# Ordering between the Scalar and Vector engines when they split a transposed embedding field out of the PSUM ring (DLRM pairwise-interaction tower, raw Bass)

A Trainium2 kernel in raw Bass, reviewed for correctness before it was run.

## The reference

~~~python
import numpy as np
import jax
import jax.numpy as jnp
def _softmax(x, axis=-1):
    return jax.nn.softmax(x, axis=axis)
def _gelu(x):
    return jax.nn.gelu(x, approximate=True)
def _silu(x):
    return jax.nn.silu(x)
def _sigmoid(x):
    return jax.nn.sigmoid(x)
def _layernorm(x, axis=-1, eps=1e-05):
    m = jnp.mean(x, axis=axis, keepdims=True)
    v = jnp.var(x, axis=axis, keepdims=True)
    return (x - m) / jnp.sqrt(v + eps)
def _scatter_add(tgt, idx, src, axis=0):
    return tgt.at[idx].add(src)
def _segment_sum(src, seg, n):
    return jax.ops.segment_sum(src, seg, n)
kernel_name = 'mk_dlrm_tower_d1_rec_r8_d90431'
def setup_inputs(seed: int=0):
    np.random.seed(seed)
    _w = jnp.asarray
    def _rec_inputs():
        import jax
        import jax.numpy as jnp
        _tk = jax.random.key(seed)
        dense_ctx = jax.random.normal(jax.random.fold_in(_tk, 190), (1024, 16), jnp.float32)
        ids = jnp.stack([jax.random.randint(jax.random.fold_in(_tk, 200 + f), (1024,), 0, v, jnp.int32) for f, v in enumerate([125000, 1000, 125000, 12500, 125000, 12500, 1250, 1000, 12500, 1000, 12500, 1000, 12500, 1250, 1250, 12500, 12500, 1000, 12500, 1250, 1250, 1000, 1250, 1250, 1250, 1250, 1000, 1000, 1000, 1000, 1000, 1000])], axis=1)
        tbl_0 = 0.05 * jax.random.normal(jax.random.fold_in(_tk, 500 + 0), (125000, 64), jnp.float32)
        tbl_1 = 0.05 * jax.random.normal(jax.random.fold_in(_tk, 500 + 1), (1000, 64), jnp.float32)
        tbl_2 = 0.05 * jax.random.normal(jax.random.fold_in(_tk, 500 + 2), (125000, 64), jnp.float32)
        tbl_3 = 0.05 * jax.random.normal(jax.random.fold_in(_tk, 500 + 3), (12500, 64), jnp.float32)
        tbl_4 = 0.05 * jax.random.normal(jax.random.fold_in(_tk, 500 + 4), (125000, 64), jnp.float32)
        tbl_5 = 0.05 * jax.random.normal(jax.random.fold_in(_tk, 500 + 5), (12500, 64), jnp.float32)
        tbl_6 = 0.05 * jax.random.normal(jax.random.fold_in(_tk, 500 + 6), (1250, 64), jnp.float32)
        tbl_7 = 0.05 * jax.random.normal(jax.random.fold_in(_tk, 500 + 7), (1000, 64), jnp.float32)
        tbl_8 = 0.05 * jax.random.normal(jax.random.fold_in(_tk, 500 + 8), (12500, 64), jnp.float32)
        tbl_9 = 0.05 * jax.random.normal(jax.random.fold_in(_tk, 500 + 9), (1000, 64), jnp.float32)
        tbl_10 = 0.05 * jax.random.normal(jax.random.fold_in(_tk, 500 + 10), (12500, 64), jnp.float32)
        tbl_11 = 0.05 * jax.random.normal(jax.random.fold_in(_tk, 500 + 11), (1000, 64), jnp.float32)
        tbl_12 = 0.05 * jax.random.normal(jax.random.fold_in(_tk, 500 + 12), (12500, 64), jnp.float32)
        tbl_13 = 0.05 * jax.random.normal(jax.random.fold_in(_tk, 500 + 13), (1250, 64), jnp.float32)
        tbl_14 = 0.05 * jax.random.normal(jax.random.fold_in(_tk, 500 + 14), (1250, 64), jnp.float32)
        tbl_15 = 0.05 * jax.random.normal(jax.random.fold_in(_tk, 500 + 15), (12500, 64), jnp.float32)
        tbl_16 = 0.05 * jax.random.normal(jax.random.fold_in(_tk, 500 + 16), (12500, 64), jnp.float32)
        tbl_17 = 0.05 * jax.random.normal(jax.random.fold_in(_tk, 500 + 17), (1000, 64), jnp.float32)
        tbl_18 = 0.05 * jax.random.normal(jax.random.fold_in(_tk, 500 + 18), (12500, 64), jnp.float32)
        tbl_19 = 0.05 * jax.random.normal(jax.random.fold_in(_tk, 500 + 19), (1250, 64), jnp.float32)
        tbl_20 = 0.05 * jax.random.normal(jax.random.fold_in(_tk, 500 + 20), (1250, 64), jnp.float32)
        tbl_21 = 0.05 * jax.random.normal(jax.random.fold_in(_tk, 500 + 21), (1000, 64), jnp.float32)
        tbl_22 = 0.05 * jax.random.normal(jax.random.fold_in(_tk, 500 + 22), (1250, 64), jnp.float32)
        tbl_23 = 0.05 * jax.random.normal(jax.random.fold_in(_tk, 500 + 23), (1250, 64), jnp.float32)
        tbl_24 = 0.05 * jax.random.normal(jax.random.fold_in(_tk, 500 + 24), (1250, 64), jnp.float32)
        tbl_25 = 0.05 * jax.random.normal(jax.random.fold_in(_tk, 500 + 25), (1250, 64), jnp.float32)
        tbl_26 = 0.05 * jax.random.normal(jax.random.fold_in(_tk, 500 + 26), (1000, 64), jnp.float32)
        tbl_27 = 0.05 * jax.random.normal(jax.random.fold_in(_tk, 500 + 27), (1000, 64), jnp.float32)
        tbl_28 = 0.05 * jax.random.normal(jax.random.fold_in(_tk, 500 + 28), (1000, 64), jnp.float32)
        tbl_29 = 0.05 * jax.random.normal(jax.random.fold_in(_tk, 500 + 29), (1000, 64), jnp.float32)
        tbl_30 = 0.05 * jax.random.normal(jax.random.fold_in(_tk, 500 + 30), (1000, 64), jnp.float32)
        tbl_31 = 0.05 * jax.random.normal(jax.random.fold_in(_tk, 500 + 31), (1000, 64), jnp.float32)
        _rk = jax.random.fold_in(_tk, 7)
        W_top1 = 0.0441942 * jax.random.normal(jax.random.fold_in(_tk, 801), (512, 512), jnp.float32)
        W_top2 = 0.0441942 * jax.random.normal(jax.random.fold_in(_tk, 802), (512, 256), jnp.float32)
        W_top3 = 0.0625 * jax.random.normal(jax.random.fold_in(_tk, 803), (256, 1), jnp.float32)
        b_top1 = jnp.zeros((512,), jnp.float32)
        b_top2 = jnp.zeros((256,), jnp.float32)
        return (dense_ctx, ids, tbl_0, tbl_1, tbl_2, tbl_3, tbl_4, tbl_5, tbl_6, tbl_7, tbl_8, tbl_9, tbl_10, tbl_11, tbl_12, tbl_13, tbl_14, tbl_15, tbl_16, tbl_17, tbl_18, tbl_19, tbl_20, tbl_21, tbl_22, tbl_23, tbl_24, tbl_25, tbl_26, tbl_27, tbl_28, tbl_29, tbl_30, tbl_31, W_top1, b_top1, W_top2, b_top2, W_top3)
    dense_ctx, ids, tbl_0, tbl_1, tbl_2, tbl_3, tbl_4, tbl_5, tbl_6, tbl_7, tbl_8, tbl_9, tbl_10, tbl_11, tbl_12, tbl_13, tbl_14, tbl_15, tbl_16, tbl_17, tbl_18, tbl_19, tbl_20, tbl_21, tbl_22, tbl_23, tbl_24, tbl_25, tbl_26, tbl_27, tbl_28, tbl_29, tbl_30, tbl_31, W_top1, b_top1, W_top2, b_top2, W_top3 = _rec_inputs()
    def _L0_rec_setup():
        import jax, jax.numpy as jnp
        import numpy as np
        key = jax.random.key(seed)
        k1, k2 = jax.random.split(key)
        B, F, D = (512, 32, 64)
        P = F * (F - 1) // 2
        x = jax.random.normal(k1, (B, F, D), dtype=jnp.float32)
        W = jax.random.normal(k2, (P, D, D), dtype=jnp.float32) * (1.0 / np.sqrt(D))
        return {'x': x, 'W': W}
    _L0_rec_all = _L0_rec_setup()
    _L0_rec_in = {k: v for k, v in _L0_rec_all.items() if k in ('W',)}
    del _L0_rec_all
    return {'dense_ctx': dense_ctx, 'ids': ids, 'tbl_0': tbl_0, 'tbl_1': tbl_1, 'tbl_2': tbl_2, 'tbl_3': tbl_3, 'tbl_4': tbl_4, 'tbl_5': tbl_5, 'tbl_6': tbl_6, 'tbl_7': tbl_7, 'tbl_8': tbl_8, 'tbl_9': tbl_9, 'tbl_10': tbl_10, 'tbl_11': tbl_11, 'tbl_12': tbl_12, 'tbl_13': tbl_13, 'tbl_14': tbl_14, 'tbl_15': tbl_15, 'tbl_16': tbl_16, 'tbl_17': tbl_17, 'tbl_18': tbl_18, 'tbl_19': tbl_19, 'tbl_20': tbl_20, 'tbl_21': tbl_21, 'tbl_22': tbl_22, 'tbl_23': tbl_23, 'tbl_24': tbl_24, 'tbl_25': tbl_25, 'tbl_26': tbl_26, 'tbl_27': tbl_27, 'tbl_28': tbl_28, 'tbl_29': tbl_29, 'tbl_30': tbl_30, 'tbl_31': tbl_31, 'W_top1': W_top1, 'b_top1': b_top1, 'W_top2': W_top2, 'b_top2': b_top2, 'W_top3': W_top3, 'L0_rec_W': _L0_rec_in['W']}
def reference(dense_ctx, ids, tbl_0, tbl_1, tbl_2, tbl_3, tbl_4, tbl_5, tbl_6, tbl_7, tbl_8, tbl_9, tbl_10, tbl_11, tbl_12, tbl_13, tbl_14, tbl_15, tbl_16, tbl_17, tbl_18, tbl_19, tbl_20, tbl_21, tbl_22, tbl_23, tbl_24, tbl_25, tbl_26, tbl_27, tbl_28, tbl_29, tbl_30, tbl_31, W_top1, b_top1, W_top2, b_top2, W_top3, L0_rec_W):
    import jax
    import jax.numpy as jnp
    def _L0_rec_ref(x, W):
        import jax, jax.numpy as jnp
        import numpy as np
        F = x.shape[1]
        idx_i, idx_j = np.triu_indices(F, k=1)
        xi = x[:, idx_i, :]
        xj = x[:, idx_j, :]
        left = jnp.einsum('bpd,pde->bpe', xi, W)
        out = jnp.sum(left * xj, axis=-1)
        return out
    e = jnp.stack([tbl_0[ids[:, 0]], tbl_1[ids[:, 1]], tbl_2[ids[:, 2]], tbl_3[ids[:, 3]], tbl_4[ids[:, 4]], tbl_5[ids[:, 5]], tbl_6[ids[:, 6]], tbl_7[ids[:, 7]], tbl_8[ids[:, 8]], tbl_9[ids[:, 9]], tbl_10[ids[:, 10]], tbl_11[ids[:, 11]], tbl_12[ids[:, 12]], tbl_13[ids[:, 13]], tbl_14[ids[:, 14]], tbl_15[ids[:, 15]], tbl_16[ids[:, 16]], tbl_17[ids[:, 17]], tbl_18[ids[:, 18]], tbl_19[ids[:, 19]], tbl_20[ids[:, 20]], tbl_21[ids[:, 21]], tbl_22[ids[:, 22]], tbl_23[ids[:, 23]], tbl_24[ids[:, 24]], tbl_25[ids[:, 25]], tbl_26[ids[:, 26]], tbl_27[ids[:, 27]], tbl_28[ids[:, 28]], tbl_29[ids[:, 29]], tbl_30[ids[:, 30]], tbl_31[ids[:, 31]]], axis=1)
    z = _L0_rec_ref(e, L0_rec_W)
    z = z.reshape(z.shape[0], -1)
    h = jnp.concatenate([z, dense_ctx], axis=1)
    h = jnp.maximum(h @ W_top1 + b_top1, 0.0)
    h = jnp.maximum(h @ W_top2 + b_top2, 0.0)
    y = h @ W_top3
    return y
_drawn_inputs = setup_inputs
def setup_inputs(seed=0):
    import zlib
    import numpy as np
    out = dict(_drawn_inputs(seed))
    spreads = {'b_top1': (0.0, 0.1), 'b_top2': (0.0, 0.1)}
    factors = {}
    for name, (base, spread) in spreads.items():
        noise = np.random.default_rng([zlib.crc32(name.encode()), seed]).standard_normal(out[name].shape)
        drawn = base * np.exp(spread * noise) if base else spread * noise
        out[name] = jnp.asarray(drawn.astype(out[name].dtype))
    for name, factor in factors.items():
        out[name] = (out[name] * factor).astype(out[name].dtype)
    return out
~~~

## The kernel before

This version failed with a data race:

~~~text
PsumBankConflict: PSUM bank conflict (core 0): DVE READ(ring) and the earlier Activation READ(ring) both use PSUM bank 0, partitions 64-95, and nothing orders them: the earlier instruction is Activation instruction #5 and engine DVE is only synchronized with Activation instructions through #4. Two engines may not access one 2048-byte PSUM bank within the same 32-partition quadrant at the same time, reads included and whether or not their bytes overlap (here partitions 64-127 on Activation and 0-127 on DVE): the bank is one single-ported RAM per partition and the hardware does not arbitrate. On trn2 the NEFF runs to completion and NRT reports TRAINIUM_NC_ERROR_TYPE_PSUM_COLLISION (NRT_EXEC_COMPLETED_WITH_ERR, code 1004), a colliding read can return corrupted data and a colliding Activation or DVE write is mostly dropped; measured for every pairing of a PE write, an Activation read or write and a DVE read or write in one block, clean across quadrants and across banks. Order the two with a semaphore wait, or put them on different banks. (neuron-cc's scheduler fences such pairs, in a pass concourse does not run; Tile serializes the accesses to each PSUM bank.)
Prior Instruction I-4624 : ACT TensorCopy out=[dt.float32@xT_set+1063936:[[16384, 64], [1, 1024]]] in=[dt.float32@ring_set+196608:[[3072, 64], [1, 1024]]]  update:S[x_ready]++1
[cut]
~~~

~~~python
import concourse.bass as bass
from concourse import mybir
from contextlib import ExitStack
FP32 = mybir.dt.float32
INT32 = mybir.dt.int32
ALU = mybir.AluOpType
ACT = mybir.ActivationFunctionType
FP32R = mybir.dt.float32r
BATCH, FIELDS, DIM, DENSE = 1024, 32, 64, 16
PAIRS = FIELDS * (FIELDS - 1) // 2
HID1, HID2 = 512, 256
PART = 128
HALF = 512
HALVES = BATCH // HALF
TILES = BATCH // PART
LEVELS = FIELDS // 2
KT = 4
O1, O2 = HID1 // PART, HID2 // PART
TURNS = [[(i, m) for m in range((i + 1) // 2, LEVELS)] for i in reversed(range(FIELDS))]
FIRST = [sum(len(t) for t in TURNS[:n]) for n in range(FIELDS + 1)]
BLOCKS = [b for t in TURNS for b in t]
NB = len(BLOCKS)
GROUP = 4
GROUPS = NB // GROUP
GROUPS_PER_KT = GROUPS // KT
CHUNK = 4
LAG = 2
AHEAD = 4
LRING, PRING, ROWRING, XRING, RAWRING = 3, 5, 5, 3, 3
def pair_row(i, j):
    return i * (2 * FIELDS - i - 1) // 2 + j - i - 1
def chunks(n):
    return (len(TURNS[n]) + CHUNK - 1) // CHUNK
CHUNKS_BEFORE = [sum(chunks(k) for k in range(n)) for n in range(FIELDS + 1)]
def prepares_after(n, k):
    return n + 1 < FIELDS and k == max(0, len(TURNS[n]) - AHEAD)
def ring_uses():
    u, of_field, of_block = 2, [0, 1], []
    for n, turn in enumerate(TURNS):
        for k in range(len(turn)):
            of_block.append(u)
            u += 1
            if prepares_after(n, k) and n + 1 > 1:
                of_field.append(u)
                u += 1
    return of_field, of_block, u
FIELD_USE, BLOCK_USE, TOP_USE = ring_uses()
USER = {**{u: ("field", n) for n, u in enumerate(FIELD_USE)}, **{u: ("block", b) for b, u in enumerate(BLOCK_USE)}}
def group_after(b):
    done = b - LAG
    return done // GROUP if done >= 0 and done % GROUP == GROUP - 1 else None
def groups_left():
    return [g for g in range(GROUPS) if GROUP * g + GROUP - 1 + LAG >= NB]
def place(b):
    g = b // GROUP
    return g // GROUPS_PER_KT, 32 * (b % GROUP) + 2 * (g % GROUPS_PER_KT)
def top1_runs(n):
    runs = {}
    for b in range(FIRST[n], FIRST[n + 1]):
        i, m = BLOCKS[b]
        part, at = place(b)
        for two in range(2):
            if 2 * m + two > i:
                runs.setdefault((part, b % GROUP, two), []).append((at + two, pair_row(i, 2 * m + two)))
    return [(part, *rows[0], len(rows)) for (part, _, _), rows in runs.items()]
def build(nc, dense_ctx, ids, tables, W_top1, b_top1, W_top2, b_top2, W_top3, W, y):
    ctx = ExitStack()
    with ctx:
        def sb(name, shape, dt=FP32):
            return ctx.enter_context(nc.sbuf_tensor(name, shape, dt))
        def sem(name):
            return ctx.enter_context(nc.semaphore(name))
        ids_sb = sb("ids_sb", [PART, TILES, FIELDS], INT32)
        dense_sb = sb("dense_sb", [PART, TILES, DENSE])
        rows = sb("rows", [PART, ROWRING, TILES, 2, DIM])
        xT = sb("xT", [PART, LEVELS, BATCH])
        xsplit = sb("xsplit", [PART, XRING, 2, BATCH], FP32R)
        wraw = sb("wraw", [PART, RAWRING, LEVELS * PART])
        wsplit = sb("wsplit", [PART, 2, LEVELS * PART], FP32R)
        prod = sb("prod", [PART, PRING, BATCH])
        w1 = sb("w1", [PART, KT, HID1])
        w1d = sb("w1d", [DENSE, HID1])
        w2 = sb("w2", [PART, O1, HID2])
        w3 = sb("w3", [PART, O2])
        b1 = sb("b1", [PART, O1])
        b2 = sb("b2", [PART, O2])
        zT = sb("zT", [PART, KT, BATCH])
        denseT = sb("denseT", [DENSE, BATCH])
        ident = sb("ident", [PART, PART])
        pick = sb("pick", [PART, 62])
        h1T, h2T = xT[:, 0:O1, :], xT[:, O1:O1 + O2, :]
        ysb = xT[0:1, O1 + O2, :]
        ring = ctx.enter_context(nc.psum_tensor("ring", [PART, LRING, HALVES, HALF], FP32))
        zacc = ctx.enter_context(nc.psum_tensor("zacc", [PART, HALVES, HALF], FP32))
        ids_in = sem("ids_in")
        dense_in = sem("dense_in")
        consts_in = sem("consts_in")
        w1_in = sem("w1_in")
        w1_zeroed = sem("w1_zeroed")
        pads_zeroed = sem("pads_zeroed")
        w_in = [sem(f"w_in{r}") for r in range(RAWRING)]
        w_high = sem("w_high")
        w_low = sem("w_low")
        rows_in = [sem(f"rows_in{r}") for r in range(ROWRING)]
        ident_zeroed = sem("ident_zeroed")
        ident_made = sem("ident_made")
        pick_zeroed = sem("pick_zeroed")
        pick_made = sem("pick_made")
        rows_twice = sem("rows_twice")
        x_transposed = sem("x_transposed")
        x_high = sem("x_high")
        x_low = sem("x_low")
        x_ready = sem("x_ready")
        dense_transposed = sem("dense_transposed")
        dense_ready = sem("dense_ready")
        left_ready = sem("left_ready")
        prod_ready = sem("prod_ready")
        groups_summed = sem("groups_summed")
        z_ready = sem("z_ready")
        h1_summed = sem("h1_summed")
        h1_ready = sem("h1_ready")
        h2_summed = sem("h2_summed")
        h2_ready = sem("h2_ready")
        y_summed = sem("y_summed")
        y_ready = sem("y_ready")
        y_out = sem("y_out")
        W1_DMAS = sum(len(top1_runs(n)) for n in range(FIELDS))
        block = ctx.enter_context(nc.Block())
        @block.sync
        def _(sp):
            sp.dma_start(ids_sb[:, :, :], ids.rearrange("(t p) f -> p t f", p=PART)).then_inc(ids_in, 16)
            for n in range(1, FIELDS):
                i = FIELDS - 1 - n
                at = DIM * (1 - i % 2)
                if n - RAWRING >= 1:
                    sp.wait_ge(w_low, CHUNKS_BEFORE[n - RAWRING + 1])
                for two in range(2):
                    sp.dma_start(
                        wraw[DIM * two:DIM * two + DIM, n % RAWRING, at:at + n * DIM].rearrange("d (p e) -> d p e", e=DIM),
                        W[pair_row(i, i + 1):pair_row(i, i + 1) + n, :, :].rearrange("p d e -> d p e"),
                    ).then_inc(w_in[n % RAWRING], 16)
                if n == 1:
                    sp.dma_start(dense_sb[:, :, :], dense_ctx.rearrange("(t p) k -> p t k", p=PART)).then_inc(dense_in, 16)
                    sp.wait_ge(w1_zeroed, 1)
                for part, partition, row, count in top1_runs(n):
                    sp.dma_start(w1[partition:partition + 2 * (count - 1) + 1:2, part, :],
                                 W_top1[row:row + 2 * GROUP * (count - 1) + 1:2 * GROUP, :]).then_inc(w1_in, 16)
            sp.dma_start(w1d[:, :], W_top1[PAIRS:PAIRS + DENSE, :]).then_inc(consts_in, 16)
            sp.dma_start(w2[:, :, :], W_top2.rearrange("(k p) n -> p k n", p=PART)).then_inc(consts_in, 16)
            sp.dma_start(w3[:, :], W_top3.rearrange("(k p) n -> p (k n)", p=PART),
                         allow_slow_non_contiguous=True).then_inc(consts_in, 16)
            sp.dma_start(b1[:, :], b_top1.rearrange("(k p) -> p k", p=PART),
                         allow_slow_non_contiguous=True).then_inc(consts_in, 16)
            sp.dma_start(b2[:, :], b_top2.rearrange("(k p) -> p k", p=PART),
                         allow_slow_non_contiguous=True).then_inc(consts_in, 16)
            sp.wait_ge(y_ready, 1)
            sp.dma_start(y.rearrange("b n -> n b"), ysb).then_inc(y_out, 16)
            sp.wait_ge(y_out, 16)
        @block.gpsimd
        def _(pool):
            nc.gpsimd.memset(ident[:, :], 0.0).then_inc(ident_zeroed, 1)
            pool.wait_ge(ident_zeroed, 1)
            nc.gpsimd.affine_select(out=ident[:, :], in_=ident[:, :], compare_op=ALU.not_equal, fill=1.0,
                                    base=0, pattern=[[-1, PART]], channel_multiplier=1).then_inc(ident_made, 1)
            pool.wait_ge(ids_in, 16)
            for n in range(FIELDS):
                f = FIELDS - 1 - n
                if n >= ROWRING:
                    pool.wait_ge(x_transposed, n - ROWRING + 1)
                for t in range(TILES):
                    nc.gpsimd.indirect_dma_start(
                        rows[:, n % ROWRING, t, 0, :], None, tables[f][:, :],
                        bass.IndirectOffsetOnAxis(ap=ids_sb[:, t, f:f + 1], axis=0),
                    ).then_inc(rows_in[n % ROWRING], 16)
        @block.tensor
        def _(pe):
            def wait_ring(u):
                if u < LRING:
                    return
                kind, k = USER[u - LRING]
                if kind == "block":
                    pe.wait_ge(prod_ready, k + 1)
                else:
                    pe.wait_ge(x_low, k + 1)
                    pe.wait_ge(x_ready, k + 1)
            def transpose_field(n):
                u = FIELD_USE[n]
                pe.wait_ge(rows_twice, n + 1)
                wait_ring(u)
                for t in range(TILES):
                    at = PART * (t % (TILES // HALVES))
                    last = nc.tensor.transpose(ring[:, u % LRING, t // (TILES // HALVES), at:at + PART],
                                               rows[:, n % ROWRING, t, :, :].rearrange("p a d -> p (a d)"), ident[:, :])
                last.then_inc(x_transposed, 1)
            def sum_group(g):
                part, k = g // GROUPS_PER_KT, g % GROUPS_PER_KT
                pe.wait_ge(prod_ready, GROUP * g + GROUP)
                if k == 0 and part > 0:
                    pe.wait_ge(z_ready, part)
                for h in range(HALVES):
                    for q in range(GROUP):
                        last = nc.tensor.matmul(zacc[32 * q:32 * q + 32, h, :], pick[:, 30 - 2 * k:62 - 2 * k],
                                                prod[:, (GROUP * g + q) % PRING, HALF * h:HALF * h + HALF],
                                                start=(k == 0), stop=(k == GROUPS_PER_KT - 1), skip_group_check=True)
                last.then_inc(groups_summed, 1)
            pe.wait_ge(ident_made, 1)
            pe.wait_ge(dense_in, 16)
            for t in range(TILES):
                at = PART * (t % (TILES // HALVES))
                last = nc.tensor.transpose(zacc[0:DENSE, t // (TILES // HALVES), at:at + PART], dense_sb[:, t, :], ident[:, :])
            last.then_inc(dense_transposed, 1)
            transpose_field(0)
            transpose_field(1)
            pe.wait_ge(dense_ready, 1)
            pe.wait_ge(pads_zeroed, 1)
            pe.wait_ge(pick_made, 2)
            for n, turn in enumerate(TURNS):
                if turn:
                    pe.wait_ge(x_low, n + 1)
                for k in range(len(turn)):
                    b = FIRST[n] + k
                    u = BLOCK_USE[b]
                    if k % CHUNK == 0:
                        pe.wait_ge(w_low, CHUNKS_BEFORE[n] + k // CHUNK + 1)
                    wait_ring(u)
                    for part in range(2):
                        for h in range(HALVES):
                            last = nc.tensor.matmul(ring[:, u % LRING, h, :], wsplit[:, n % 2, PART * k:PART * k + PART],
                                                    xsplit[:, n % XRING, 1 - part, HALF * h:HALF * h + HALF],
                                                    start=(part == 0), stop=(part == 1))
                    last.then_inc(left_ready, 1)
                    if prepares_after(n, k) and n + 1 > 1:
                        transpose_field(n + 1)
                    g = group_after(b)
                    if g is not None:
                        sum_group(g)
            for g in groups_left():
                sum_group(g)
            pe.wait_ge(prod_ready, NB)
            pe.wait_ge(w1_in, 16 * W1_DMAS)
            pe.wait_ge(consts_in, 16 * 5)
            for o in range(O1):
                cols = slice(PART * o, PART * o + PART)
                if o >= LRING:
                    pe.wait_ge(h1_ready, o - LRING + 1)
                for h in range(HALVES):
                    at = slice(HALF * h, HALF * h + HALF)
                    nc.tensor.matmul(ring[:, o % LRING, h, :], w1d[:, cols], denseT[:, at], start=True, stop=False)
                    for k in range(KT):
                        if o == 0 and h == 0:
                            pe.wait_ge(z_ready, k + 1)
                        last = nc.tensor.matmul(ring[:, o % LRING, h, :], w1[:, k, cols], zT[:, k, at],
                                                start=False, stop=(k == KT - 1))
                last.then_inc(h1_summed, 1)
            for o in range(O2):
                for h in range(HALVES):
                    for k in range(O1):
                        if o == 0 and h == 0:
                            pe.wait_ge(h1_ready, max(k, 1) + 1)
                        last = nc.tensor.matmul(ring[:, (O1 + o) % LRING, h, :], w2[:, k, PART * o:PART * o + PART],
                                                h1T[:, k, HALF * h:HALF * h + HALF], start=(k == 0), stop=(k == O1 - 1))
                last.then_inc(h2_summed, 1)
            for k in range(O2):
                pe.wait_ge(h2_ready, k + 1)
                for h in range(HALVES):
                    last = nc.tensor.matmul(ring[0:1, (O1 + O2) % LRING, h, :], w3[:, k:k + 1],
                                            h2T[:, k, HALF * h:HALF * h + HALF], start=(k == 0), stop=(k == O2 - 1))
            last.then_inc(y_summed, 1)
        @block.vector
        def _(dve):
            nc.vector.memset(pick[:, :], 0.0).then_inc(pick_zeroed, 1)
            nc.vector.memset(wsplit[:, 1, 0:DIM].bitcast(FP32), 0.0).then_inc(pads_zeroed, 1)
            nc.vector.memset(w1[:, :, :], 0.0).then_inc(w1_zeroed, 1)
            dve.wait_ge(pick_zeroed, 1)
            nc.vector.memset(pick[0:DIM, 30:31], 1.0).then_inc(pick_made, 1)
            nc.vector.memset(pick[DIM:PART, 31:32], 1.0).then_inc(pick_made, 1)
            def weights_low(n, c):
                dve.wait_ge(w_high, n)
                i = FIELDS - 1 - n
                first = DIM * (1 - i % 2) if c == 0 else PART * CHUNK * c
                cols = slice(first, PART * min(len(TURNS[n]), CHUNK * (c + 1)))
                nc.vector.tensor_tensor(wsplit[DIM:PART, n % 2, cols], wraw[DIM:PART, n % RAWRING, cols],
                                        wsplit[DIM:PART, n % 2, cols].bitcast(FP32), ALU.subtract).then_inc(w_low, 1)
            def field_low(n):
                dve.wait_ge(x_high, n + 1)
                u = FIELD_USE[n]
                nc.vector.tensor_tensor(xsplit[:, n % XRING, 1, :], ring[:, u % LRING, :, :].rearrange("p h c -> p (h c)"),
                                        xsplit[:, n % XRING, 0, :].bitcast(FP32), ALU.subtract).then_inc(x_low, 1)
            weights_low(1, 0)
            field_low(0)
            field_low(1)
            for n, turn in enumerate(TURNS):
                for k, (i, m) in enumerate(turn):
                    b = FIRST[n] + k
                    u = BLOCK_USE[b]
                    dve.wait_ge(left_ready, b + 1)
                    if k == 0:
                        dve.wait_ge(x_ready, n + 1)
                    if b >= PRING:
                        dve.wait_ge(groups_summed, (b - PRING) // GROUP + 1)
                    nc.vector.tensor_tensor(prod[:, b % PRING, :], ring[:, u % LRING, :, :].rearrange("p h c -> p (h c)"),
                                            xT[:, m, :], ALU.mult).then_inc(prod_ready, 1)
                    if n + 1 < FIELDS:
                        for c in range(chunks(n + 1)):
                            if k == min(CHUNK * c, len(turn) - 1):
                                weights_low(n + 1, c)
                    if n + 1 < FIELDS and n + 1 > 1 and k == min(max(0, len(turn) - AHEAD) + 1, len(turn) - 1):
                        field_low(n + 1)
        @block.scalar
        def _(act):
            def copy_rows(n):
                act.wait_ge(rows_in[n % ROWRING], 16 * TILES * (n // ROWRING + 1))
                nc.scalar.copy(rows[:, n % ROWRING, :, 1, :], rows[:, n % ROWRING, :, 0, :]).then_inc(rows_twice, 1)
            def copy_field(n):
                u = FIELD_USE[n]
                act.wait_ge(x_transposed, n + 1)
                if n >= XRING:
                    act.wait_ge(left_ready, FIRST[n - XRING + 1])
                flat = ring[:, u % LRING, :, :].rearrange("p h c -> p (h c)")
                nc.scalar.copy(xsplit[:, n % XRING, 0, :], flat).then_inc(x_high, 1)
                f = FIELDS - 1 - n
                half = slice(DIM * (f % 2), DIM * (f % 2) + DIM)
                nc.scalar.copy(xT[half, f // 2, :], flat[half, :]).then_inc(x_ready, 1)
            def weights_high(n):
                i = FIELDS - 1 - n
                act.wait_ge(w_in[n % RAWRING], 32 * ((n - 1) // RAWRING + 1 if n % RAWRING else n // RAWRING))
                if n > 2:
                    act.wait_ge(left_ready, FIRST[n - 1])
                cols = slice(DIM * (1 - i % 2), PART * len(TURNS[n]))
                nc.scalar.copy(wsplit[:, n % 2, cols], wraw[:, n % RAWRING, cols]).then_inc(w_high, 1)
            def copy_part(g):
                part = g // GROUPS_PER_KT
                act.wait_ge(groups_summed, g + 1)
                nc.scalar.copy(zT[:, part, :], zacc[:, :, :].rearrange("p h c -> p (h c)")).then_inc(z_ready, 1)
            weights_high(1)
            act.wait_ge(dense_transposed, 1)
            nc.scalar.copy(denseT[:, :], zacc[0:DENSE, :, :].rearrange("p h c -> p (h c)")).then_inc(dense_ready, 1)
            copy_rows(0)
            copy_field(0)
            copy_rows(1)
            copy_field(1)
            for n, turn in enumerate(TURNS):
                if turn and n + 1 < FIELDS:
                    weights_high(n + 1)
                    copy_rows(n + 1)
                for k in range(len(turn)):
                    if prepares_after(n, k) and n + 1 > 1:
                        copy_field(n + 1)
                    g = group_after(FIRST[n] + k)
                    if g is not None and g % GROUPS_PER_KT == GROUPS_PER_KT - 1:
                        copy_part(g)
            copy_part(GROUPS - 1)
            act.wait_ge(consts_in, 16 * 5)
            for o in range(O1):
                act.wait_ge(h1_summed, o + 1)
                nc.scalar.activation(h1T[:, o, :], ring[:, o % LRING, :, :].rearrange("p h c -> p (h c)"), ACT.Relu,
                                     bias=b1[:, o:o + 1]).then_inc(h1_ready, 1)
            for o in range(O2):
                act.wait_ge(h2_summed, o + 1)
                nc.scalar.activation(h2T[:, o, :], ring[:, (O1 + o) % LRING, :, :].rearrange("p h c -> p (h c)"), ACT.Relu,
                                     bias=b2[:, o:o + 1]).then_inc(h2_ready, 1)
            act.wait_ge(y_summed, 1)
            nc.scalar.copy(ysb, ring[0:1, (O1 + O2) % LRING, :, :].rearrange("p h c -> p (h c)")).then_inc(y_ready, 1)
TABLES = [f"tbl_{f}" for f in range(FIELDS)]
INPUTS = ["dense_ctx", "ids", *TABLES, "W_top1", "b_top1", "W_top2", "b_top2", "W_top3", "L0_rec_W"]
def kernel(**inputs):
    import numpy as np
    import concourse.bacc as bacc
    from concourse.bass_utils import run_bass_kernel_spmd
    nc = bacc.Bacc("TRN2", target_bir_lowering=False, num_devices=1)
    arrays, aps = {}, {}
    for name in INPUTS:
        a = np.ascontiguousarray(inputs[name])
        arrays[f"in_{name}"] = a
        aps[name] = nc.dram_tensor(f"in_{name}", a.shape, mybir.dt.from_np(a.dtype), kind="ExternalInput").ap()
    y = nc.dram_tensor("out_y", (BATCH, 1), FP32, kind="ExternalOutput").ap()
    build(nc, aps["dense_ctx"], aps["ids"], [aps[t] for t in TABLES], aps["W_top1"], aps["b_top1"],
          aps["W_top2"], aps["b_top2"], aps["W_top3"], aps["L0_rec_W"], y)
    r = run_bass_kernel_spmd(nc, [arrays], core_ids=[0])
    return r.results[0]["out_y"]
~~~

## The change

Each gathered field is transposed into a slot of the PSUM `ring`. The Scalar engine copies it from there into the rounded high part of `xsplit` and into `xT`, and the Vector engine subtracts the high part to form the low part. The change makes `field_low` wait for the Scalar engine's second read of the slot, through `x_ready`, as well as for the high part. The two engines then never read the same PSUM banks at the same time, and the rest of the pipeline keeps its schedule.

~~~diff
--- before.py
+++ after.py
@@ -282,8 +282,9 @@
                 nc.vector.tensor_tensor(wsplit[DIM:PART, n % 2, cols], wraw[DIM:PART, n % RAWRING, cols],
                                         wsplit[DIM:PART, n % 2, cols].bitcast(FP32), ALU.subtract).then_inc(w_low, 1)
             def field_low(n):
                 dve.wait_ge(x_high, n + 1)
+                dve.wait_ge(x_ready, n + 1)
                 u = FIELD_USE[n]
                 nc.vector.tensor_tensor(xsplit[:, n % XRING, 1, :], ring[:, u % LRING, :, :].rearrange("p h c -> p (h c)"),
                                         xsplit[:, n % XRING, 0, :].bitcast(FP32), ALU.subtract).then_inc(x_low, 1)
             weights_low(1, 0)
~~~

## The check

The check is the build for the chip, then a run in the instruction-level simulator with its race detector on. The run must end, and the outputs must be finite and agree with the reference within bounds. The ways it can end:

A. it passes
B. a data race: two accesses to the same memory (SBUF, PSUM or DRAM) that nothing orders, a PSUM bank conflict among them
C. a semaphore race: a wait that different increments can meet, or an increment or clear that is not ordered with a wait and can change what the wait sees
D. deadlock or hang: instructions wait on each other for ever, whether the build finds the cycle, the simulator stops, or the run times out
E. NaN or inf turns up in an output or on the way
F. wrong values: finite, but they differ from the reference by more than the check allows
G. a read of memory that was never written or still holds another tile's data, or an access out of bounds
H. the build refuses the kernel: no space, an operand or instruction that the hardware rules do not allow, or a check of the builder such as low-precision accumulation
I. the chip stops the program with an error

## The review, before the run

**The reported conflict.** `copy_field(n)` reads the slot twice on ACT. The `xsplit` copy increments `x_high`, and the `xT` copy increments `x_ready`. `field_low(n)` now has `dve.wait_ge(x_ready, n + 1)`. Only ACT increments `x_ready`, once per field and in order, so n+1 means the second read of field n is complete. ACT has no wait between the two copies, so the new wait adds no edge to an engine that waits on DVE. It cannot close a cycle that the `x_high` wait did not already have.

**Other users of the ring banks.** A slot is two whole banks. Before PE rewrites use u, `wait_ring(u)` waits for use u-3: `prod_ready` for a block, `x_low` and `x_ready` for a field. The readers then follow PE through `left_ready` or `x_transposed`. An ACT field read after a DVE block read in the same slot is ordered DVE, `prod_ready`, PE, `x_transposed`, ACT. The reverse case passes through `x_ready` and `left_ready`.

**Tail reuse of the ring.** h1 o=3 reuses slot 0 after `h1_ready` 1. h2 uses slots 1 and 2 after `h1_ready` 2 and later 3 and 4. y uses slot 0 after 4. All are safe.

**zacc.** Only PE and ACT touch it. `dense_ready` precedes the first group, and `z_ready` ≥ part precedes each part's `start`. The four column groups sit in different quadrants, so each `start` clears only its own written-bits. All 128 partitions are written before `copy_part`.

**Deadlock, the place of least trust.** The uses run F0 F1 B0 F2 B1 F3 B2 F4 B3 B4 F5 B5.
- B3 (u=8) waits on F3, whose `field_low` runs after B1.
- F4 (u=7) waits on B1.
- B5 (u=11) waits on B3.
- In long turns the field follows block k, and block k+3 is the first to need it. DVE issues `field_low` after block k+1.
- DVE block b waits for group (b-5)//4. PE sums group g at block 4g+5 ≤ b and needs only products through 4g+3.
- Group 63 falls outside the loop and is covered by `groups_left()` and `copy_part(GROUPS - 1)`.

No cycle was found.

**SBUF reuse.**
- `xsplit` slot n-3 is overwritten after `left_ready` ≥ `FIRST[n-2]`. For n=3 that wait is for 0, but `x_transposed` 4 follows `prod_ready` 1, which DVE raises after `field_low(0)`.
- `wsplit` is overwritten after `left_ready` ≥ `FIRST[n-1]`.
- `wraw` is overwritten after every low chunk of n-3, which follows ACT's read through `w_high`.
- `rows` is overwritten after `x_transposed` of n-5.
- `prod` is overwritten after `groups_summed`.
- `xT` becomes `h1T`, `h2T` and `ysb` only after `prod_ready` 256. Field n+1 writes level (i-1)//2, below the levels that turn n reads.

**Semaphore counts.** `w_in[r]` gets 32 per round. The next round is issued only after the earlier wait, through `w_low`. `rows_in[r]` gets 128 per round and is gated the same way. `w1_in` and `consts_in` are awaited only at their totals. `weights_low` issues every chunk exactly once and in order.

**Unwritten memory.** The pad columns 0:64 of `wsplit` slot 1 are zeroed, and only odd n has a pad. `w1` is zeroed before its row DMAs, and PE waits for `w1_in`. Both halves of each `xT` level that is read are filled, level 15 by fields 31 and 30.

**Indices and numerics.** `place(b)` gives partition 32q+2k+two, which matches the shifted `pick` window. `top1_runs` steps partitions by 2 and rows by 8, matching four levels of j. Stacked high and low weights against low and then high x give the full product, and the remaining matmuls are fp32. ACT and DVE do the PSUM evacuation, as the Trainium skill's PSUM page requires.

**Build.** The earlier version built and reached the simulator, and one more wait changes no operand.

Chances: A 0.88, B 0.05, C 0.01, D 0.02, E 0.005, F 0.02, G 0.005, H 0.005, I 0.005.

Forecast: A.

## The result

The version passed the check.

## Why

**The reported pair.** The earlier run decides where the fault lay. The printed ACT copy reads `ring_set+196608` with a row of 3072, so it starts at partition 64, column 0, which is slot 0. It writes `xT_set+1063936`, which is 64·16384 + 15·1024: upper half, level 15. That is f = 31, so n = 0.

ACT's code order gives `weights_high(1)`, the `denseT` copy, `copy_rows(0)`, the `x_high` copy, then the `x_ready` copy. Counted from one, that makes #5 the reader and #4 the last ACT instruction DVE knew of. This fits `dve.wait_ge(x_high, n + 1)` in `field_low(0)`. The DVE instruction itself falls in the cut text.

**Why one wait is enough.** The added `dve.wait_ge(x_ready, n + 1)` names a semaphore that ACT alone raises, once per field, on the second read itself. The value n + 1 therefore means that ACT has finished both reads of field n's slot. The same line serves all 32 fields.

**Why it does not hang.** In `copy_field`, ACT comes first with two consecutive copies and no wait between them. DVE's `field_low` is the waiter. Once `x_high` reaches n + 1, nothing that depends on DVE stands between ACT and `x_ready`.

**Slots changing hands.** PE orders the ACT and DVE reads that belong to different uses of one slot. `wait_ring` waits for `prod_ready` of a block, or for both `x_low` and `x_ready` of a field, three uses back. A new reader then waits for `left_ready` or `x_transposed`; in the tail, `pe.wait_ge(prod_ready, NB)` and the `h1_summed` waits do the same. Since `x_low` now follows `x_ready`, the `x_ready` wait in `wait_ring` is implied by the one above it. The DVE wait at `k == 0` is likewise implied.

**The accumulator.** PE and ACT share `zacc`. `pe.wait_ge(dense_ready, 1)` covers the dense copy, and `pe.wait_ge(z_ready, part)` covers each later part. The four `start` matmuls in one bank go to different quadrants, so they do not clear each other's bits, by the rule in the Trainium skill's PSUM page.

**Slips that would have broken it (not run).**
- Waiting for `n` instead of `n + 1` would cover only the previous field, and `field_low(0)` could again read beside ACT.
- Placing the wait after the `tensor_tensor` would leave the same overlap.
- Adding an ACT wait for `x_low` to reach n + 1 between the two copies, on top of this wait, would hang: ACT would hold back `x_ready` until `x_low`, and DVE would hold back `x_low` until `x_ready`.
- An `x_ready` increment on the first copy would mean nothing for the second.

**What is not settled.** The message printed from the earlier run shows one conflict, so it says nothing about later fields. The pass and the identical code per field cover those. No run leaves out any other wait, so none of them is shown to be needed. The numerical margin and the time cost of the extra wait are not shown.

## On a chip

The Trainium skill's PSUM page reports that overlapping ACT and DVE reads of one bank and quadrant raise the collision on trn2, so the ordering added here matters there as well, and it rests on a semaphore raised by the reading instruction itself. Whether the chip rounds the `FP32R` copies and multiplies them as the simulator does, which the high and low split relies on, is left open: nothing shown covers it. No run on a chip is shown.

## The review in hindsight

The forecast of A was right. The step that decided it was "Only ACT increments `x_ready`, once per field and in order, so n+1 means the second read of field n is complete." The review paired this with the observation that ACT has no wait between its two copies, which settles the reported pair and whether the new wait can add a cycle. The ring order F0 F1 B0 F2 B1 F3 and the block-to-field distances were worked out correctly with numbers.

One sentence is loose: "the new wait adds no edge to an engine that waits on DVE". It holds for direct waits, since ACT waits on no semaphore that DVE raises, but ACT does depend on DVE through PE, for example in `copy_part` through `groups_summed` and `prod_ready`. The argument rests on the sentence that follows it, that no cycle arises beyond those the `x_high` wait already allowed.

The review also took the reported pair as given. Decoding the printed offsets and counting ACT's first five instructions would have shown that it is field 0 and that the wait addresses that very pair.

## What to carry to other kernels

When one engine reads a PSUM slot several times and another engine joins in, wait for the last of those reads as well as for the one whose result is needed: simultaneous reads of one bank and quadrant by two engines conflict even with no data dependency. When adding such a wait, check that the engine waited for has no wait of its own between the increment already awaited and the new one. A wait there that depends on what the waiting engine does after the new wait closes a cycle.
